# A change to a kernel

A Trainium2 kernel in raw Bass. Each change is traced through the code before it is run; then its result is given, and at the end why.

## The kernel

This version passes the check below. Parts that the changes do not touch are left out, as marked.

~~~python
from contextlib import ExitStack
import concourse.bass as bass
from concourse import mybir
F32 = mybir.dt.float32
F32R = mybir.dt.float32r
U32 = mybir.dt.uint32
ALU = mybir.AluOpType
ACT = mybir.ActivationFunctionType
AX = mybir.AxisListType
P = 128
D = 512
NT = 16
NB = 8
NL = 2
SLOTS = NL * NB
LAST = 2 * SLOTS - 1
RING = 15
XR = 5
EPS = 1e-5
LOWEST = -3e38
SEMS = """axn oxn fxn at ft ah fh al fl nba nbf nga ngf nea nef npa npf nca ncf q0 q1 q2 qe0 qe1 qe2 sw0 sw1 sw2 rc0 rc1 rc2 rs0 rs1
rs2 ra0 ra1 ra2 rh0 rh1 rh2 rl0 rl1 rl2 vt ve st0 st1 st2 st3 sa m mz ml mt mc md0 md1 b ex sel pq pv oe0 oe1 xc
# ... lines 23 to 26 left out
    def __init__(self, e):
        self.e, self.passed = e, {}
    def wait_ge(self, sem, value):
        if value > self.passed.get(id(sem), 0):
            self.passed[id(sem)] = value
            self.e.wait_ge(sem, value)
def hybrid_block_kernel(nc, x_in, wqa, woa, wqb, wob, wg, wb, wl, bias_in, trig_in, kmask_in, krow_in, iden_in,
                        mask_in, iota_in, sums, mid, out):
    with ExitStack() as ctx:
        def sb(name, shape, dt):
            return ctx.enter_context(nc.sbuf_tensor(name, shape, dt))
        def pb(name, shape):
            return ctx.enter_context(nc.psum_tensor(name, shape, F32))
        X = sb("X", [P, 2 * XR, D], F32)
# ... lines 41 to 45 left out
        WG = sb("WG", [P, 4, 272], F32R)
# ... lines 47 to 51 left out
        XH = sb("XH", [P, 4, D], F32R)
        XL = sb("XL", [P, 4, D], F32R)
        Qf = sb("Qf", [P, 6, 256], F32)
        Qs = sb("Qs", [P, 5, 256], F32)
        R = sb("R", [P, 9, 256], F32R)
        Rh = sb("Rh", [P, 4, 256], F32R)
        QK = sb("QK", [P, 4, 1536], F32R)
        V = sb("V", [P, 2, 2, 8, 32], F32)
        PT = sb("PT", [P, RING, 512], F32)
        EF = sb("EF", [P, 2, 2, 2, 128], F32)
        ND = sb("ND", [P, 2, 2, 2, 128], F32)
        Lc = sb("Lc", [P, 128], F32)
        OH = sb("OH", [P, 4, 2, 128], F32R)
        OL = sb("OL", [P, 4, 2, 128], F32R)
# ... lines 66 to 83 left out
        LH = sb("LH", [P, 256], F32R)
        LL = sb("LL", [P, 256], F32R)
# ... lines 86 to 92 left out
        def queries(p, k):
            return QK[0:k, p % 4, 0:1024].rearrange("r (j q t) -> r j q t", j=4, q=2)
        def keys(p, k):
            return QK[0:k, p % 4, 1024:1536].rearrange("r (a q t) -> r a q t", a=2, q=2)
        SA = [pb(f"SA{i}", [P, 512]) for i in range(2)]
        SB = [pb(f"SB{i}", [P, 512]) for i in range(2)]
        T = [pb(f"T{i}", [P, 512]) for i in range(4)]
        S = {name: ctx.enter_context(nc.semaphore("s_" + name)) for name in SEMS.split()}
        def cols(dram, c, n):
            return dram[c * P:(c + 1) * P, 0:n]
        NL_ = Qs[:, 0:4, :].rearrange("p (o q) (j t) -> p o q j t", o=2, j=2)
# ... lines 104 to 117 left out
        def place(k):
            return k + 5 if 8 <= k < 12 else k - 4 if 12 <= k < 17 else k
# ... lines 120 to 136 left out
        def xi(c, n):
            return n % 2 + 2 * int(c == "f" or n // 2 == 1)
        def xt(n):
            return 2 * (n // 2 % XR) + n % 2
        def chunks(b):
            return slice(2 * b, 2 * b + 2) if b < 2 else slice(4, 5)
        def roped(b):
            return R[:, 2 * b:2 * b + 2, :] if b < 2 else R[:, 8:9, :]
        def trigs(i, b):
            return trig[:, i, :].unsqueeze(1).to_broadcast([P, 2 if b < 2 else 1, 256])
# ... lines 147 to 174 left out
        def normalise(e, w, h):
# ... lines 176 to 178 left out
            d = ND[:, 1, :, :, :].rearrange("p q j t -> p (q j t)")
            e.tensor_tensor(n, n, d, ALU.mult).then_inc(S["mu"], 1)
        def out_low(e, w, h):
            s, G = divmod(h, 2)
            w.wait_ge(S["oh"], h + 1)
            w.wait_ge(S["om"], 2 * s)
            w.wait_ge(S["ol"], h)
            c = slice(2 * G, 2 * G + 2)
            e.tensor_tensor(OL[:, c, :, :].rearrange("p j q t -> p q j t"), ND[:, 0, :, :, :],
                            OH[:, c, :, :].rearrange("p j q t -> p q j t").bitcast(F32),
                            ALU.subtract).then_inc(S["ol"], 1)
        block = ctx.enter_context(nc.Block())
        @block.sync
        def _(e):
# ... lines 193 to 222 left out
            def xq(h, q):
                w.wait_ge(S[f"oe{q}"], h + 1)
                e.dma_start(NL_[1:P:2, 0, q, :, :], EF[0:P:2, 1, q, :, :]).then_inc(S[f"xq{q}"], 16)
                e.dma_start(NL_[0:P:2, 1, q, :, :], EF[1:P:2, 0, q, :, :]).then_inc(S[f"xq{q}"], 16)
# ... lines 227 to 230 left out
            def rr(h):
                w.wait_ge(S["rd"], 16 * (h + 1))
                w.wait_ge(S["mu"], h)
                for o in range(2):
                    e.dma_start(ND[o:P:2, 1, :, :, :].rearrange("p q j t -> p (q j t)"), sums.rearrange(
# ... lines 236 to 248 left out
            def load(k):
                e.dma_start(wland[k], wch[k][0]).then_inc(S[f"wl{k}"], 16)
# ... lines 251 to 307 left out
            xl(15); st(52, 0); st(53, 0); st(52, 2); st(53, 2); xc(24); st(54, 0); st(54, 2); st(54, 1); rd(24)
            sw(14, 2); rr(24); st(55, 0); st(55, 1); st(55, 2); sw(14, 0); xc(25); rd(25); sw(14, 1); rr(25)
            st(56, 1); store(22); store(23); st(57, 1); st(56, 0); st(57, 0); st(56, 2); st(57, 2); xc(26)
            st(58, 0); st(58, 2); st(58, 1); rd(26); sw(15, 2); rr(26); st(59, 0); st(59, 1); st(59, 2)
            sw(15, 0); xc(27); rd(27); rr(27); sw(15, 1); st(60, 1); store(24); store(25); st(61, 1); st(60, 0)
            st(61, 0); st(60, 2); st(61, 2); xc(28); st(62, 0); st(62, 2); st(62, 1); rd(28); rr(28); st(63, 0)
            st(63, 1); st(63, 2); xc(29); rd(29); store(26); rr(29); store(27); xc(30); rd(30); rr(30); xq(31, 0); xq(31, 1)
            store(28); store(29); store(30); store(31)
            for i in range(4):
                w.wait_ge(S[f"out{i}"], 16 * (2 * NT // 4))
        @block.tensor
        def _(e):
            w = Waits(e)
            def front(c, n, t, free):
                w.wait_ge(S[c + "xn"], n + 1)
                w.wait_ge(S["c_id"], 16)
                if free[0]:
                    w.wait_ge(S[free[0]], free[1] + 1)
                for k in range(4):
                    ins = e.transpose(t[:, k * P:(k + 1) * P], xn[:, int(c == "f"), k * P:(k + 1) * P], iden[:, :])
                ins.then_inc(S[c + "t"], 1)
            def warm(n, c=256):
                w.wait_ge(S["vinit"], 1)
                for i in range(n):
                    e.matmul(SB[1][:, 0:c], V[:, 0, 0, 0:4, :].rearrange("p g d -> p (g d)"),
                             V[:, :, :, :, :].rearrange("p s o g d -> p (s o g d)")[:, 0:c], start=True, stop=True,
                             skip_group_check=True)
            def qkv(s, b, k, t, free=("", 0)):
                weight(w, k if s < NB else 17 + k)
                w.wait_ge(S["al"], 2 * s + 2)
                if free[0]:
                    w.wait_ge(S[free[0]], free[1] + 1)
                for i in range(2):
                    o = t[:, i * 256:(i + 1) * 256]
                    r = slice(2, 4) if s == 1 else slice(0, 2)
                    xh, xl = XH[:, r, k * P:(k + 1) * P], XL[:, r, k * P:(k + 1) * P]
                    c = slice((2 * b + i) * P, (2 * b + i + 1) * P)
                    e.matmul(o, WQh[:, k, c], xh, start=(k == 0 and i == 0), stop=False, skip_group_check=True)
                    e.matmul(o, WQh[:, k, c], xl, start=False, stop=False, skip_group_check=True)
                    ins = e.matmul(o, WQl[:, k, c], xh, start=False, stop=(k == 3), skip_group_check=True)
                if k == 3:
                    ins.then_inc(S[f"q{b}"], 1)
            def vT(s, t, free):
                w.wait_ge(S["qe2"], s + 1)
                if free[0]:
                    w.wait_ge(S[free[0]], free[1] + 1)
# ... lines 354 to 356 left out
            def A(p, i):
                s, gg = divmod(p, 4)
                k = 6 * p + i
                w.wait_ge(S[f"st{gg}"], 48 * (s + 1))
                w.wait_ge(S["m"], k - 1)
                t = SA[k % 2]
                if i >= 2:
                    e.matmul(t[:, :], queries(p, 96)[:, i - 2, 1, :], QK[0:96, gg, 1024:1536], start=True, stop=True,
                             skip_group_check=True).then_inc(S["sa"], 1)
                    return
                for j in range(2):
                    ins = e.matmul(t[:, j * 256:(j + 1) * 256].rearrange("p (a k) -> p a k", a=2),
                                   queries(p, 96)[:, 2 * i + j, 0, :], keys(p, 96)[:, :, 0, :], start=True, stop=True,
                                   skip_group_check=True)
                ins.then_inc(S["sa"], 1)
            def M2(p, t, free):
                w.wait_ge(S["m"], 6 * p + 6)
                w.wait_ge(S["mz"], 1)
                if free[0]:
                    w.wait_ge(S[free[0]], free[1] + 1)
                e.transpose(t[:, 0:128], nm[:, p % 2, :, :].rearrange("p r m -> p (r m)"), iden[:, :]).then_inc(S["mt"], 1)
            def B(u, i):
                p, k = u // 2, 3 * u + i
                w.wait_ge(S[f"md{p % 2}"], 32 * (p // 2 + 1))
                w.wait_ge(S["kr"], 4)
                w.wait_ge(S["ex"], k - 1)
                e.matmul(SB[k % 2][:, :].rearrange("p (j q) -> p j q", j=4), keys(p, 100)[:, u % 2, i // 2, :],
                         queries(p, 100)[:, :, min(i, 1), :], start=True, stop=True,
                         skip_group_check=True).then_inc(S["b"], 1)
            def PV(h, t0, free0, t1, free1):
                s, G = divmod(h, 2)
                w.wait_ge(S["ex"], 12 * h + 12)
                w.wait_ge(S["sel"], 8 * h + 8)
                w.wait_ge(S["ve"], s + 1)
                w.wait_ge(S["vinit"], 1)
                for free in (free0, free1):
                    if free[0]:
                        w.wait_ge(S[free[0]], free[1] + 1)
                for i in range(3):
                    for c in range(4):
                        u = 4 * h + c
                        ins = e.matmul((t0 if i == 0 else t1)[32 * c:32 * c + 32, :], V[:, s % 2, i // 2, 4 * G + c, :],
                                       PT[:, (3 * u + i) % RING, :], start=(i < 2), stop=(i != 1), skip_group_check=True)
                    if i == 0:
                        ins.then_inc(S["pq"], 1)
                ins.then_inc(S["pv"], 1)
            def oM(n, k, t, free=("", 0)):
                weight(w, 4 + k if n < NT else 21 + k)
                if n // 2 == SLOTS - 1 and k > 1:
                    w.wait_ge(S["nlo"], n % 2 + 1)
                else:
                    w.wait_ge(S["ol"], 2 * (n // 2) + 1 + k // 2)
                if free[0]:
                    w.wait_ge(S[free[0]], free[1] + 1)
                h, low = OH[:, k, n % 2, :], OL[:, k, n % 2, :]
                e.matmul(t[:, :], h, WOh[:, k, :], start=(k == 0), stop=False, skip_group_check=True)
                e.matmul(t[:, :], h, WOl[:, k, :], start=False, stop=False, skip_group_check=True)
                ins = e.matmul(t[:, :], low, WOh[:, k, :], start=False, stop=(k == 3), skip_group_check=True)
                if k == 3:
                    ins.then_inc(S["om"], 1)
            def fA(n, k, t, free=("", 0)):
                weight(w, 8 + k)
                w.wait_ge(S["fl"], n + 1)
                if free[0]:
                    w.wait_ge(S[free[0]], free[1] + 1)
                e.matmul(t[:, 0:272], XH[:, 2 + n % 2, k * P:(k + 1) * P], WG[:, k, :], start=(k == 0), stop=False,
                         skip_group_check=True)
                ins = e.matmul(t[:, 136:272], XL[:, 2 + n % 2, k * P:(k + 1) * P], WG[:, k, 0:136], start=False,
                               stop=(k == 3), skip_group_check=True)
                if k == 3:
                    ins.then_inc(S["fA"], 1)
            def fB(n, k, t, free=("", 0)):
                weight(w, 12 + k)
                w.wait_ge(S["fl"], n + 1)
                if free[0]:
                    w.wait_ge(S[free[0]], free[1] + 1)
                xh, xl = XH[:, 2 + n % 2, k * P:(k + 1) * P], XL[:, 2 + n % 2, k * P:(k + 1) * P]
                e.matmul(t[:, :], xh, WBh[:, k, :], start=(k == 0), stop=False, skip_group_check=True)
                e.matmul(t[:, :], xh, WBl[:, k, :], start=False, stop=False, skip_group_check=True)
                ins = e.matmul(t[:, :], xl, WBh[:, k, :], start=False, stop=False, skip_group_check=True)
                if k == 3:
                    ins.then_inc(S["fb"], 1)
# ... lines 439 to 592 left out
            B(113, 0); fB(24, 2, T[2]); B(113, 1); A(58, 3); qkv(15, 1, 2, T[0]); A(58, 4); B(113, 2)
            qkv(15, 1, 3, T[0]); fW(12, T[1], ("ve", 15)); fB(24, 3, T[2]); fB(25, 0, T[3], ("ml", 57))
            A(58, 5); B(114, 0); fB(25, 1, T[3]); fC(24, T[2]); B(114, 1); B(114, 2); M2(58, T[0], ("qe1", 15))
            A(59, 0); A(59, 1); fB(25, 2, T[3]); B(115, 0); fB(25, 3, T[3]); fC(25, T[3]); B(115, 1); A(59, 2)
            oM(26, 0, T[1], ("ll", 12)); B(115, 2); oM(26, 1, T[1]); A(59, 3); A(59, 4)
            oM(27, 0, T[2], ("fx", 24)); B(116, 0); A(59, 5); B(116, 1); oM(26, 2, T[1]); oM(27, 1, T[2])
            oM(26, 3, T[1]); B(116, 2); oM(27, 2, T[2]); M2(59, T[0], ("ml", 58)); B(117, 0)
            PV(28, T[3], ("fx", 25), T[1], ("ox", 26)); oM(27, 3, T[2]); B(117, 1); A(60, 0); A(60, 1)
            B(117, 2); B(118, 0); B(118, 1); A(60, 2); A(60, 3); front("f", 26, T[0], ("ml", 59)); B(118, 2)
            B(119, 0); A(60, 4); front("f", 27, T[3], ("oe0", 28)); A(60, 5); A(61, 0); B(119, 1); B(119, 2)
            fA(26, 0, T[2], ("ox", 27)); fA(26, 1, T[2]); M2(60, T[1], ("oe1", 28)); A(61, 1); fA(26, 2, T[2])
            fA(26, 3, T[2]); fB(26, 0, T[0], ("fl", 26)); A(61, 2); fA(27, 0, T[3], ("fl", 27)); fA(27, 1, T[3])
            fA(27, 2, T[3]); fA(27, 3, T[3]); A(61, 3); PV(29, T[1], ("ml", 60), T[2], ("fg", 26)); A(61, 4)
            A(61, 5); B(120, 0); fB(26, 1, T[0]); B(120, 1); A(62, 0); fB(26, 2, T[0]); B(120, 2); A(62, 1)
            M2(61, T[3], ("fg", 27)); fW(13, T[2], ("oe1", 29)); B(121, 0); A(62, 2); fB(26, 3, T[0]); B(121, 1)
            A(62, 3); B(121, 2); fB(27, 0, T[1], ("oe0", 29)); A(62, 4); fC(26, T[0]); fB(27, 1, T[1]); A(62, 5)
            B(122, 0); B(122, 1); A(63, 0); fB(27, 2, T[1]); B(122, 2); M2(62, T[3], ("ml", 61)); A(63, 1)
            B(123, 0); fB(27, 3, T[1]); fC(27, T[1]); B(123, 1); A(63, 2); oM(28, 0, T[2], ("ll", 13))
            B(123, 2); oM(28, 1, T[2]); A(63, 3); A(63, 4); oM(29, 0, T[0], ("fx", 26)); B(124, 0); A(63, 5)
            B(124, 1); oM(29, 1, T[0]); oM(28, 2, T[2]); oM(28, 3, T[2]); B(124, 2); oM(29, 2, T[0])
            M2(63, T[3], ("ml", 62)); B(125, 0); B(125, 1); PV(30, T[1], ("fx", 27), T[2], ("ox", 28)); oM(29, 3, T[0])
            B(125, 2); B(126, 0); front("f", 28, T[3], ("ml", 63)); B(126, 1); B(126, 2); B(127, 0); B(127, 1)
            B(127, 2); fA(28, 0, T[0], ("ox", 29)); fA(28, 1, T[0]); fA(28, 2, T[0]); fA(28, 3, T[0])
            PV(31, T[1], ("oe0", 30), T[3], ("fl", 28)); front("f", 29, T[0], ("fg", 28))
            fB(28, 0, T[2], ("oe1", 30)); fB(28, 1, T[2]); fB(28, 2, T[2]); fA(29, 0, T[1], ("oe0", 31)); fA(29, 1, T[1])
            fA(29, 2, T[1]); fA(29, 3, T[1]); fB(28, 3, T[2]); oM(30, 0, T[3], ("oe1", 31)); oM(30, 1, T[3])
            oM(30, 2, T[3]); oM(30, 3, T[3]); oM(31, 0, T[1], ("fg", 29)); oM(31, 1, T[1]); oM(31, 2, T[1])
            oM(31, 3, T[1]); fB(29, 0, T[0], ("fl", 29)); front("f", 30, T[3], ("ox", 30)); fW(14, T[1], ("ox", 31))
            fB(29, 1, T[0]); fA(30, 0, T[1], ("ll", 14)); fA(30, 1, T[1]); fA(30, 2, T[1]); fA(30, 3, T[1])
            fB(29, 2, T[0]); front("f", 31, T[3], ("fl", 30)); fB(29, 3, T[0]); fC(28, T[2])
            fA(31, 0, T[3], ("fl", 31)); fA(31, 1, T[3]); fA(31, 2, T[3]); fA(31, 3, T[3]); fC(29, T[0])
            fB(30, 0, T[2], ("fx", 28)); fB(30, 1, T[2]); fB(30, 2, T[2]); fB(30, 3, T[2])
            fB(31, 0, T[0], ("fx", 29)); fB(31, 1, T[0]); fW(15, T[1], ("fg", 30)); fB(31, 2, T[0]); fB(31, 3, T[0])
            fC(30, T[2]); fC(31, T[0])
        @block.scalar
        def _(e):
            w = Waits(e)
            def copy(dst, src):
                return e.activation(dst, src, ACT.Copy)
            def high(c, n, t):
                w.wait_ge(S[c + "t"], n + 1)
                x_free(w, c, n)
                copy(XH[:, xi(c, n), :], t[:, :]).then_inc(S[c + "h"], 1)
# ... lines 636 to 670 left out
            def mc(p, t):
                w.wait_ge(S["mt"], p + 1)
                w.wait_ge(S[f"md{p % 2}"], 32 * (p // 2))
                copy(mT[:, p % 2, 0, :], t[0:16, 0:128]).then_inc(S["mc"], 1)
            def mr(p):
                w.wait_ge(S["mc"], p + 1)
                w.wait_ge(S["b"], 6 * p - 18)
                e.dma_start(QK[96:98, p % 4, 0:1024].bitcast(F32),
                            mT[:, p % 2, 0, :].bitcast(F32)).then_inc(S[f"md{p % 2}"], 16)
                w.wait_ge(S["ml"], p + 1)
                e.dma_start(QK[98:100, p % 4, 0:1024].bitcast(F32),
                            mT[:, p % 2, 1, :].bitcast(F32)).then_inc(S[f"md{p % 2}"], 16)
            def ex(u, i):
                k = 3 * u + i
                w.wait_ge(S["b"], k + 1)
                if k >= RING:
                    w.wait_ge(S["pv"], (k - RING) // 12 + 1)
                elif k < 6:
                    w.wait_ge(S["wlv"], 4)
                else:
                    w.wait_ge(S["wlp"], k - 5)
                e.activation(PT[:, k % RING, :], SB[k % 2][:, :], ACT.Exp, scale=0.25).then_inc(S["ex"], 1)
            def oe(h, q, t):
                w.wait_ge(S["pv" if q else "pq"], h + 1)
                w.wait_ge(S["xc"], 16 * h)
                w.wait_ge(S["lc"], 16 * h)
                w.wait_ge(S["kr"], 4)
                if h == LAST:
                    for b in range(3):
                        w.wait_ge(S[f"ra{b}"], SLOTS)
                else:
                    w.wait_ge(S["ol"], h)
                src = t[:, :].rearrange("p (j o t) -> p o j t", j=2, o=2)
                copy(EF[:, :, q, :, :], src)
                if h == LAST:
                    copy(NL_[:, :, q, :, :], src).then_inc(S[f"oe{q}"], 1)
                else:
                    copy(ND[:, 0, q, :, :], src[:, 0, :, :]).then_inc(S[f"oe{q}"], 1)
            def oh(h):
                s, G = divmod(h, 2)
                w.wait_ge(S["mu"], h + 1)
                w.wait_ge(S["om"], 2 * s)
                copy(OH[:, 2 * G:2 * G + 2, :, :].rearrange("p j q t -> p q j t"),
                     ND[:, 0, :, :, :]).then_inc(S["oh"], 1)
            def hq(h, q):
                s, G = divmod(h, 2)
                w.wait_ge(S["nmu"], q + 1)
                w.wait_ge(S["om"], 2 * s)
                copy(OH[:, 2 * G:2 * G + 2, q, :], NL_[:, 0, q, :, :]).then_inc(S["nhi"], 1)
            def norm(c, n):
                f, i, t = int(c == "f"), n % 2, xt(n)
                w.wait_ge(S["np" + c], n + 1)
                w.wait_ge(S[c + "t"], n)
                e.activation(nb[:, f, i:i + 1], nme[:, f, i:i + 1], ACT.Identity,
                             scale=rs[:, f, i:i + 1]).then_inc(S["nc" + c], 1)
                w.wait_ge(S["nc" + c], n + 1)
                e.activation(xn[:, f, :], X[:, t, :], ACT.Identity, bias=nb[:, f, i:i + 1],
                             scale=rs[:, f, i:i + 1]).then_inc(S[c + "xn"], 1)
            def krows():
                w.wait_ge(S["c_kr"], 16)
                for n in range(4):
                    copy(QK[96:100, n, 1024:1536],
                         ND[96:100, 0, :, :, :].rearrange("r q j t -> r (q j t)")).then_inc(S["kr"], 1)
            def fe(n, t):
                w.wait_ge(S["fA"], n + 1)
                w.wait_ge(S["wt"], n // 2)
                copy(glo[:, n % 2, :], t[:, 0:136]).then_inc(S["fe"], 1)
            def gate_exp(s):
                w.wait_ge(S["mi"], 2 * s + 2)
                w.wait_ge(S["tw"], s)
                for i in range(2):
                    e.activation(gx[:, i:i + 1], mx[:, i, 0:1], ACT.Exp, bias=mx[:, i, 1:2], scale=-1.0).then_inc(
                        S["gx"], 1)
                copy(mif[:, :, :], mi[:, :, 0:2]).then_inc(S["mif"], 1)
                w.wait_ge(S["gx"], 2 * s + 2)
                e.activation(gn[:, :], gx[:, :], ACT.Copy, bias=0.5, scale=0.5).then_inc(S["gn"], 1)
            def gw(s):
                w.wait_ge(S["w0"], s + 1)
                for i in range(2):
                    ins = e.activation(wsel[:, i, 1:2], gx[:, i:i + 1], ACT.Identity, scale=wsel[:, i, 0:1])
                ins.then_inc(S["w1"], 1)
            def lora_high(s, t):
                w.wait_ge(S["wt"], s + 1)
                w.wait_ge(S["fC"], 2 * s)
                copy(LH[:, :], t[:, 0:256]).then_inc(S["wh"], 1)
# ... lines 756 to 786 left out
            for s in range(4, 12):
# ... lines 788 to 794 left out
                norm("f", 2 * s - 4); ex(8 * s - 2, 0); qe(s + 1, 2, T[3]); ex(8 * s - 2, 1)
                norm("f", 2 * s - 3); high("f", 2 * s - 4, T[1]); ex(8 * s - 2, 2); ex(8 * s - 1, 0)
                high("f", 2 * s - 3, T[3])
                if s == 9:
                    wh(24)
                mc(4 * s, T[2]); ex(8 * s - 1, 1); ex(8 * s - 1, 2); fe(2 * s - 4, T[1]); mr(4 * s)
                qe(s + 1, 0, T[0]); fe(2 * s - 3, T[1]); oh(2 * s - 2); gate_exp(s - 2); gw(s - 2)
                oe(2 * s - 1, 1, T[2]); ex(8 * s, 0); oe(2 * s - 1, 0, T[0]); ex(8 * s, 1); ex(8 * s, 2)
                ve(s + 1, T[2]); mc(4 * s + 1, T[0]); ex(8 * s + 1, 0); mr(4 * s + 1); rh(s + 1, 2)
                if s == 6:
                    wh(17)
                ex(8 * s + 1, 1); ex(8 * s + 1, 2)
                if s == 6:
                    wh(18)
                lora_high(s - 2, T[2]); qe(s + 1, 1, T[1]); norm("a", 2 * s + 4); ex(8 * s + 2, 0)
                mc(4 * s + 2, T[1]); rh(s + 1, 0)
                if s == 6:
                    wh(19)
                ex(8 * s + 2, 1)
                if s == 6:
                    wh(20)
                mr(4 * s + 2); ex(8 * s + 2, 2); high("a", 2 * s + 4, T[2]); ex(8 * s + 3, 0); oh(2 * s - 1)
                ex(8 * s + 3, 1); norm("a", 2 * s + 5); ex(8 * s + 3, 2); high("a", 2 * s + 5, T[3])
                ex(8 * s + 4, 0); ex(8 * s + 4, 1); rh(s + 1, 1); mc(4 * s + 3, T[3]); mr(4 * s + 3)
                ex(8 * s + 4, 2); oe(2 * s, 0, T[1]); oe(2 * s, 1, T[2]); ex(8 * s + 5, 0); ex(8 * s + 5, 1)
            ex(93, 2); norm("f", 20); norm("a", 28); ex(94, 0); qe(13, 2, T[3]); ex(94, 1); norm("f", 21)
            high("f", 20, T[0]); ex(94, 2); ex(95, 0); high("f", 21, T[2]); mc(48, T[3]); ex(95, 1); ex(95, 2)
            fe(20, T[0]); mr(48); qe(13, 0, T[1]); oh(22); fe(21, T[3]); gate_exp(10); oe(23, 1, T[1]); gw(10)
            ex(96, 0); oe(23, 0, T[0]); ex(96, 1); ex(96, 2); rh(13, 2); ve(13, T[0]); mc(49, T[1]); ex(97, 0)
            rh(13, 0); mr(49); ex(97, 1); ex(97, 2); lora_high(10, T[0]); qe(13, 1, T[3]); ex(98, 0); ex(98, 1)
            mc(50, T[3]); ex(98, 2); high("a", 28, T[0]); mr(50); ex(99, 0); oh(23); ex(99, 1); norm("a", 29)
            ex(99, 2); ex(100, 0); high("a", 29, T[0]); ex(100, 1); rh(13, 1); ex(100, 2); mc(51, T[1]); mr(51)
            oe(24, 0, T[0]); oe(24, 1, T[2]); ex(101, 0); ex(101, 1); norm("a", 30); ex(101, 2); norm("f", 22)
            qe(14, 2, T[1]); ex(102, 0); ex(102, 1); norm("f", 23); high("f", 22, T[3]); ex(102, 2); ex(103, 0)
            high("f", 23, T[2]); mc(52, T[1]); ex(103, 1); ex(103, 2); mr(52); fe(22, T[3]); qe(14, 0, T[0])
            oh(24); fe(23, T[1]); gate_exp(11); oe(25, 1, T[0]); gw(11); ex(104, 0); oe(25, 0, T[3]); ex(104, 1)
            ex(104, 2); rh(14, 2); ve(14, T[3]); mc(53, T[0]); ex(105, 0); rh(14, 0); ex(105, 1); mr(53)
            ex(105, 2); lora_high(11, T[3]); qe(14, 1, T[1]); ex(106, 0); ex(106, 1); mc(54, T[1]); ex(106, 2)
            high("a", 30, T[3]); mr(54); ex(107, 0); norm("a", 31); ex(107, 1); oh(25); ex(107, 2); rh(14, 1)
            ex(108, 0); high("a", 31, T[3]); ex(108, 1); ex(108, 2); mc(55, T[0]); mr(55); oe(26, 0, T[3])
            oe(26, 1, T[2]); ex(109, 0); ex(109, 1); ex(109, 2); norm("f", 24); qe(15, 2, T[0]); ex(110, 0)
            ex(110, 1); norm("f", 25); high("f", 24, T[1]); ex(110, 2); ex(111, 0); high("f", 25, T[2])
            mc(56, T[0]); ex(111, 1); ex(111, 2); fe(24, T[1]); mr(56); qe(15, 0, T[3]); oh(26); fe(25, T[0])
            gate_exp(12); oe(27, 1, T[3]); gw(12); ex(112, 0); oe(27, 0, T[1]); ex(112, 1); ex(112, 2)
            rh(15, 2); ve(15, T[1]); mc(57, T[3]); ex(113, 0); rh(15, 0); mr(57); ex(113, 1); ex(113, 2)
            lora_high(12, T[1]); qe(15, 1, T[0]); ex(114, 0); ex(114, 1); mc(58, T[0]); ex(114, 2); ex(115, 0)
            mr(58); oh(27); ex(115, 1); ex(115, 2); ex(116, 0); ex(116, 1); rh(15, 1); ex(116, 2); mc(59, T[0])
            mr(59); oe(28, 0, T[3]); oe(28, 1, T[1]); ex(117, 0); ex(117, 1); ex(117, 2); norm("f", 26)
            ex(118, 0); ex(118, 1); norm("f", 27); high("f", 26, T[0]); ex(118, 2); ex(119, 0)
            high("f", 27, T[3]); ex(119, 1); ex(119, 2); mc(60, T[1]); fe(26, T[2]); mr(60); fe(27, T[3])
            oh(28); gate_exp(13); oe(29, 1, T[2]); gw(13); ex(120, 0); oe(29, 0, T[1]); ex(120, 1); ex(120, 2)
            mc(61, T[3]); lora_high(13, T[2]); ex(121, 0); mr(61); ex(121, 1); ex(121, 2); ex(122, 0)
            ex(122, 1); ex(122, 2); mc(62, T[3]); ex(123, 0); mr(62); ex(123, 1); ex(123, 2); oh(29); ex(124, 0)
            ex(124, 1); ex(124, 2); mc(63, T[3]); mr(63); ex(125, 0); oe(30, 0, T[1]); ex(125, 1)
            oe(30, 1, T[2]); norm("f", 28); ex(125, 2); ex(126, 0); ex(126, 1); high("f", 28, T[3]); ex(126, 2)
            ex(127, 0); ex(127, 1); ex(127, 2); fe(28, T[0]); norm("f", 29); oe(31, 0, T[1]); oe(31, 1, T[3])
            high("f", 29, T[0]); oh(30); hq(31, 0); fe(29, T[1]); gate_exp(14); hq(31, 1); gw(14); norm("f", 30)
            high("f", 30, T[3]); lora_high(14, T[1]); norm("f", 31); fe(30, T[1]); high("f", 31, T[3])
            fe(31, T[3]); gate_exp(15); gw(15); lora_high(15, T[1])
        @block.vector
        def _(e):
            w = Waits(e)
            def split_low_v(k):
                split_low(e, w, k)
            def low(c, n, t):
                w.wait_ge(S[c + "h"], n + 1)
                x_free(w, c, n)
                e.tensor_tensor(XL[:, xi(c, n), :], t[:, :], XH[:, xi(c, n), :].bitcast(F32),
                                ALU.subtract).then_inc(S[c + "l"], 1)
            def stats(c, n):
                f, i, t = int(c == "f"), n % 2, xt(n)
                s = n // 2
                if c == "f":
                    w.wait_ge(S["ox"], n + 1)
                elif n < 2:
                    w.wait_ge(S[f"x0_{n}"], 16)
                elif s < XR:
                    w.wait_ge(S[f"x{s}"], 16)
                else:
                    w.wait_ge(S[f"xl{s % 2}"], 16 * ((s - XR) // 2 + 1))
                e.bn_stats(st6[:, f, i, :], X[:, t, :]).then_inc(S["nb" + c], 1)
                w.wait_ge(S["nb" + c], n + 1)
                e.bn_aggr(mv[:, f, i, :], st6[:, f, i, :]).then_inc(S["ng" + c], 1)
                w.wait_ge(S["ng" + c], n + 1)
                w.wait_ge(S["np" + c], n - 1)
                w.wait_ge(S[c + "xn"], n - 1)
                e.tensor_scalar(nme[:, f, i:i + 1], mv[:, f, i, 0:1], -1.0, None, ALU.mult)
                e.tensor_scalar(ve_[:, f, i:i + 1], mv[:, f, i, 1:2], EPS, None, ALU.add).then_inc(S["ne" + c], 1)
            def Am(p, i):
                k = 6 * p + i
                w.wait_ge(S["sa"], k + 1)
                w.wait_ge(S["mz"], 1)
                if i == 0:
                    w.wait_ge(S["mt"], p - 1)
                w.wait_ge(S["c_mask"], 16)
                n = 128 if i < 2 else 256
                for j in range(512 // n):
                    a, h, q = (j % 2, 2 * i + j // 2, 0) if i < 2 else (j, i - 2, 1)
                    x = SA[k % 2][:, j * n:(j + 1) * n]
                    ins = e.tensor_tensor_reduce(x, x, mask[:, 256 - n:256], 1.0, LOWEST, ALU.add, ALU.max,
                                                 nm[:, p % 2, 0, 8 * a + 2 * h + q:8 * a + 2 * h + q + 1])
                ins.then_inc(S["m"], 1)
            def ml(p, t):
                w.wait_ge(S["mc"], p + 1)
                e.tensor_tensor(mT[:, p % 2, 1, :], t[0:16, 0:128], mT[:, p % 2, 0, :].bitcast(F32),
                                ALU.subtract).then_inc(S["ml"], 1)
# ... lines 901 to 908 left out
            def rp(h):
                w.wait_ge(S["lc"], 16 * (h + 1))
                e.reciprocal(Lc[:, :], Lc[:, :]).then_inc(S["rp"], 1)
            def rq(h, q):
                w.wait_ge(S[f"xq{q}"], 32)
                e.reciprocal(NL_[:, 1, q, :, :], NL_[:, 1, q, :, :]).then_inc(S["rp"], 1)
            def mq(h, q):
                w.wait_ge(S["rp"], h + 1 + q)
                e.tensor_tensor(NL_[:, 0, q, :, :], NL_[:, 0, q, :, :], NL_[:, 1, q, :, :], ALU.mult).then_inc(S["nmu"], 1)
            def lq(h, q):
                G = h % 2
                w.wait_ge(S["nhi"], q + 1)
                e.tensor_tensor(OL[:, 2 * G:2 * G + 2, q, :], NL_[:, 0, q, :, :],
                                OH[:, 2 * G:2 * G + 2, q, :].bitcast(F32), ALU.subtract).then_inc(S["nlo"], 1)
            def mu(h):
                normalise(e, w, h)
            def ol(h):
                out_low(e, w, h)
            def ox(n, t):
                w.wait_ge(S["om"], n + 1)
                e.tensor_tensor(X[:, xt(n), :], t[:, :], X[:, xt(n), :], ALU.add).then_inc(S["ox"], 1)
            def fE(n, t):
                w.wait_ge(S["fe"], n + 1)
                e.tensor_tensor(glo[:, n % 2, :], t[:, 136:272], glo[:, n % 2, :], ALU.add).then_inc(S["fg"], 1)
            def fG(s):
                w.wait_ge(S["fg"], 2 * s + 2)
                w.wait_ge(S["w1"], s)
                for i in range(2):
                    e.max(mx[:, i, :], glo[:, i, 128:136]).then_inc(S["mx"], 1)
                for i in range(2):
                    w.wait_ge(S["mx"], 2 * s + i + 1)
                    e.max_index(mi[:, i, :], mx[:, i, :], glo[:, i, 128:136]).then_inc(S["mi"], 1)
            def gr(s):
                w.wait_ge(S["gn"], s + 1)
                e.reciprocal(wsel[:, :, 0], gn[:, :]).then_inc(S["w0"], 1)
                w.wait_ge(S["c_iota"], 16)
                w.wait_ge(S["mif"], s + 1)
                w.wait_ge(S["wf"], s)
                e.tensor_tensor(tw.rearrange("p i k x -> p (i k) x"), iota[:, :].unsqueeze(1).to_broadcast([P, 4, 8]),
                                mif.rearrange("p i k -> p (i k)").unsqueeze(2).to_broadcast([P, 4, 8]),
                                ALU.is_equal).then_inc(S["te"], 1)
            def lora_low(s, t):
                w.wait_ge(S["wh"], s + 1)
                w.wait_ge(S["fC"], 2 * s)
                e.tensor_tensor(LL[:, :], t[:, 0:256], LH[:, :].bitcast(F32), ALU.subtract).then_inc(S["ll"], 1)
            def fx(n, t):
                w.wait_ge(S["fC"], n + 1)
                w.wait_ge(S["xb"], n + 1)
                e.tensor_tensor(X[:, xt(n), :], t[:, :], X[:, xt(n), :], ALU.add).then_inc(S["fx"], 1)
# ... lines 958 to 967 left out
            Am(6, 0); Am(6, 1); Am(6, 2); ml(5, T[0]); Am(6, 3); Am(6, 4); rp(1); Am(6, 5); rl(2, 2)
            ml(6, T[1]); Am(7, 0); Am(7, 1); Am(7, 2); low("a", 6, T[2]); Am(7, 3); Am(7, 4); stats("a", 9)
            Am(7, 5); low("a", 7, T[3]); ox(0, T[1]); stats("f", 0); ml(7, T[3]); ox(1, T[0]); stats("f", 1)
            Am(8, 0); Am(8, 1); rp(2); Am(8, 2); Am(8, 3); Am(8, 4); low("f", 0, T[1]); Am(8, 5); Am(9, 0)
            low("f", 1, T[3]); ml(8, T[2]); Am(9, 1); fE(0, T[1]); Am(9, 2); Am(9, 3); Am(9, 4); fE(1, T[1])
            fG(0); gr(0); Am(9, 5); Am(10, 0); Am(10, 1); Am(10, 2); ml(9, T[0]); rp(3); Am(10, 3); rl(3, 2)
            Am(10, 4); lora_low(0, T[2]); Am(10, 5); fx(0, T[3]); ml(10, T[1]); Am(11, 0); Am(11, 1)
            low("a", 8, T[2]); fx(1, T[0]); Am(11, 2); Am(11, 3); Am(11, 4); Am(11, 5); low("a", 9, T[3])
            ox(2, T[1]); stats("f", 2); ml(11, T[3]); stats("a", 10); stats("a", 11); ox(3, T[0]); stats("f", 3)
            Am(12, 0); Am(12, 1); rp(4); Am(12, 2); Am(12, 3); Am(12, 4); Am(12, 5); low("f", 2, T[1])
            Am(13, 0); low("f", 3, T[3]); ml(12, T[2]); Am(13, 1); fE(2, T[1]); Am(13, 2); Am(13, 3); Am(13, 4)
            fE(3, T[1]); Am(13, 5); fG(1); gr(1); Am(14, 0); Am(14, 1); Am(14, 2); ml(13, T[0]); rp(5)
            Am(14, 3); rl(4, 2); Am(14, 4); lora_low(1, T[2]); Am(14, 5); fx(2, T[3]); ml(14, T[1]); Am(15, 0)
            Am(15, 1); low("a", 10, T[2]); fx(3, T[0]); Am(15, 2); Am(15, 3); Am(15, 4); Am(15, 5)
            low("a", 11, T[3]); ox(4, T[1]); stats("f", 4); ml(15, T[3])
            for s in range(4, 12):
                ox(2 * s - 3, T[0]); stats("f", 2 * s - 3); Am(4 * s, 0); Am(4 * s, 1); rp(2 * s - 2)
                Am(4 * s, 2); Am(4 * s, 3); Am(4 * s, 4); Am(4 * s, 5); low("f", 2 * s - 4, T[1])
                Am(4 * s + 1, 0); low("f", 2 * s - 3, T[3]); ml(4 * s, T[2]); Am(4 * s + 1, 1)
                fE(2 * s - 4, T[1]); Am(4 * s + 1, 2); Am(4 * s + 1, 3); stats("a", 2 * s + 4)
                fE(2 * s - 3, T[1]); fG(s - 2); Am(4 * s + 1, 4); gr(s - 2); Am(4 * s + 1, 5); Am(4 * s + 2, 0)
                stats("a", 2 * s + 5); Am(4 * s + 2, 1); ml(4 * s + 1, T[0]); Am(4 * s + 2, 2); rp(2 * s - 1)
                Am(4 * s + 2, 3); rl(s + 1, 2); lora_low(s - 2, T[2]); Am(4 * s + 2, 4); Am(4 * s + 2, 5)
                ml(4 * s + 2, T[1]); fx(2 * s - 4, T[3]); Am(4 * s + 3, 0); Am(4 * s + 3, 1)
                fx(2 * s - 3, T[0]); Am(4 * s + 3, 2); Am(4 * s + 3, 3); Am(4 * s + 3, 4)
                low("a", 2 * s + 4, T[2]); low("a", 2 * s + 5, T[3]); Am(4 * s + 3, 5); ox(2 * s - 2, T[1])
                ml(4 * s + 3, T[3]); stats("f", 2 * s - 2)
            stats("a", 28); stats("a", 29); ox(21, T[0]); stats("f", 21); Am(48, 0); Am(48, 1); rp(22)
            Am(48, 2); Am(48, 3); Am(48, 4); Am(48, 5); low("f", 20, T[0]); Am(49, 0); low("f", 21, T[2])
            ml(48, T[3]); Am(49, 1); fE(20, T[0]); Am(49, 2); Am(49, 3); Am(49, 4); fE(21, T[3]); Am(49, 5)
            fG(10); gr(10); Am(50, 0); Am(50, 1); Am(50, 2); ml(49, T[1]); rp(23); Am(50, 3); rl(13, 2)
            lora_low(10, T[0]); Am(50, 4); Am(50, 5); fx(20, T[2]); ml(50, T[3]); Am(51, 0); Am(51, 1)
            low("a", 28, T[0]); fx(21, T[1]); Am(51, 2); Am(51, 3); Am(51, 4); Am(51, 5); low("a", 29, T[0])
            ox(22, T[2]); stats("a", 30); ml(51, T[1]); stats("f", 22); stats("a", 31); ox(23, T[3])
            stats("f", 23); Am(52, 0); Am(52, 1); rp(24); Am(52, 2); Am(52, 3); Am(52, 4); Am(52, 5)
            low("f", 22, T[3]); Am(53, 0); low("f", 23, T[2]); ml(52, T[1]); Am(53, 1); Am(53, 2); fE(22, T[3])
            Am(53, 3); Am(53, 4); fE(23, T[1]); fG(11); gr(11); Am(53, 5); Am(54, 0); Am(54, 1); Am(54, 2)
            ml(53, T[0]); rp(25); Am(54, 3); rl(14, 2); lora_low(11, T[3]); Am(54, 4); Am(54, 5); fx(22, T[2])
            ml(54, T[1]); Am(55, 0); Am(55, 1); low("a", 30, T[3]); fx(23, T[0]); Am(55, 2); Am(55, 3)
            Am(55, 4); Am(55, 5); low("a", 31, T[3]); ox(24, T[2]); stats("f", 24); ml(55, T[0]); ox(25, T[1])
            stats("f", 25); Am(56, 0); Am(56, 1); rp(26); Am(56, 2); Am(56, 3); Am(56, 4); Am(56, 5)
            low("f", 24, T[1]); Am(57, 0); low("f", 25, T[2]); ml(56, T[0]); Am(57, 1); fE(24, T[1]); Am(57, 2)
            Am(57, 3); Am(57, 4); fE(25, T[0]); Am(57, 5); fG(12); gr(12); Am(58, 0); Am(58, 1); Am(58, 2)
            ml(57, T[3]); rp(27); Am(58, 3); rl(15, 2); lora_low(12, T[1]); Am(58, 4); Am(58, 5); fx(24, T[2])
            Am(59, 0); ml(58, T[0]); Am(59, 1); fx(25, T[3]); Am(59, 2); Am(59, 3); Am(59, 4); Am(59, 5)
            ox(26, T[1]); stats("f", 26); ml(59, T[0]); ox(27, T[2]); stats("f", 27); Am(60, 0); Am(60, 1)
            rp(28); Am(60, 2); Am(60, 3); Am(60, 4); low("f", 26, T[0]); Am(60, 5); Am(61, 0)
            low("f", 27, T[3]); ml(60, T[1]); Am(61, 1); fE(26, T[2]); Am(61, 2); Am(61, 3); fE(27, T[3])
            fG(13); gr(13); Am(61, 4); Am(61, 5); Am(62, 0); Am(62, 1); ml(61, T[3]); Am(62, 2)
            lora_low(13, T[2]); rp(29); Am(62, 3); Am(62, 4); fx(26, T[0]); Am(62, 5); Am(63, 0); Am(63, 1)
            ml(62, T[3]); fx(27, T[1]); Am(63, 2); Am(63, 3); Am(63, 4); Am(63, 5); ox(28, T[2]); stats("f", 28)
            ml(63, T[3]); ox(29, T[0]); stats("f", 29); rp(30); low("f", 28, T[3]); fE(28, T[0]); low("f", 29, T[0])
            rq(31, 0); mq(31, 0); lq(31, 0); fE(29, T[1]); fG(14); rq(31, 1); mq(31, 1); gr(14); lq(31, 1)
            ox(30, T[3]); stats("f", 30); ox(31, T[1]); stats("f", 31); low("f", 30, T[3]); lora_low(14, T[1])
            fE(30, T[1]); low("f", 31, T[3]); fx(28, T[2]); fE(31, T[3]); fG(15); fx(29, T[0]); gr(15)
            lora_low(15, T[1]); fx(30, T[2]); fx(31, T[0])
        @block.gpsimd
        def _(e):
            w = Waits(e)
            def power(c, n, m=1):
                f, i = int(c == "f"), n % 2
                w.wait_ge(S["ne" + c], n + m)
                w.wait_ge(S[c + "xn"], n + m - 2)
                e.tensor_tensor(rs[:, f, i:i + m], ve_[:, f, i:i + m], half[:, 0:m], ALU.pow).then_inc(S["np" + c], m)
            def addbias(n):
                w.wait_ge(S["c_bias"], 16)
                w.wait_ge(S["fxn"], n + 1)
                t = xt(n)
                e.tensor_tensor(X[:, t, :], X[:, t, :], bias[:, :], ALU.add).then_inc(S["xb"], 1)
            def causal(u, i):
                k = 3 * u + i
                blk = PT[:, k % RING, :].rearrange("p (j q) -> p j q", j=4)
                w.wait_ge(S["ex"], k + 1)
                e.affine_select(out=blk, in_=blk, compare_op=ALU.is_ge, fill=0.0, base=0,
                                pattern=[[0, 4], [1, 128]], channel_multiplier=-1).then_inc(S["sel"], 1)
# ... lines 1043 to 1048 left out
            def rl(s, b):
                rope_rl(e, w, s, b)
            def mu(h):
                normalise(e, w, h)
            def ol(h):
                out_low(e, w, h)
            def gt(s):
                w.wait_ge(S["te"], s + 1)
                w.wait_ge(S["w1"], s + 1)
                t4 = tw.rearrange("p i k x -> p (i k) x")
                e.tensor_tensor(t4, t4, wsel.rearrange("p i k -> p (i k)").unsqueeze(2).to_broadcast([P, 4, 8]),
                                ALU.mult).then_inc(S["tw"], 1)
            def fH(s):
                w.wait_ge(S["tw"], s + 1)
                w.wait_ge(S["wt"], s)
                e.tensor_tensor(wf[:, :, :], tw[:, :, 0, :], tw[:, :, 1, :], ALU.add).then_inc(S["wf"], 1)
                w.wait_ge(S["wf"], s + 1)
                lo = glo[:, :, 0:128].rearrange("p i (a r) -> p i a r", r=16)
                e.tensor_tensor(lo, lo, wf[:, :, :].unsqueeze(3).to_broadcast([P, 2, 8, 16]),
                                ALU.mult).then_inc(S["lw"], 1)
# ... lines 1069 to 1095 left out
            rl(3, 1); causal(20, 0); causal(20, 2); power("a", 10, 2); causal(21, 0); power("f", 2, 2)
            causal(21, 2); addbias(2); causal(22, 0); addbias(3); causal(22, 2); causal(23, 0); rs_(4, 2); mu(4)
            causal(23, 2); ol(4); rc(4, 0); rc(4, 2); rs_(4, 0); ra(4, 2); gt(1); ra(4, 0); fH(1); causal(24, 0)
            causal(24, 2); causal(25, 0); rl(4, 0); causal(25, 2); rc(4, 1); causal(26, 0); mu(5); rs_(4, 1)
            causal(26, 2); ol(5); causal(27, 0); ra(4, 1); causal(27, 2); causal(28, 0); rl(4, 1); causal(28, 2)
            causal(29, 0); power("f", 4, 2)
            for s in range(4, 12):
                if s == 9:
# ... lines 1104 to 1106 left out
                if s == 9:
                    split_low_p(23)
                addbias(2 * s - 4); addbias(2 * s - 3); causal(8 * s - 3, 2); causal(8 * s - 2, 0)
                if s == 9:
                    split_low_p(24)
                causal(8 * s - 2, 2); causal(8 * s - 1, 0); causal(8 * s - 1, 2); mu(2 * s - 2); rs_(s + 1, 2)
                ol(2 * s - 2); rc(s + 1, 0); rc(s + 1, 2); ra(s + 1, 2); rs_(s + 1, 0); gt(s - 2)
                power("a", 2 * s + 4, 2); fH(s - 2); ra(s + 1, 0); causal(8 * s, 0); causal(8 * s, 2)
                if s == 6:
                    split_low_p(17)
# ... lines 1117 to 1119 left out
                if s == 6:
                    split_low_p(19)
                rs_(s + 1, 1); mu(2 * s - 1)
                if s == 6:
                    split_low_p(20)
                ol(2 * s - 1); causal(8 * s + 2, 0); causal(8 * s + 2, 2); causal(8 * s + 3, 0); ra(s + 1, 1)
                causal(8 * s + 3, 2); rl(s + 1, 0); rl(s + 1, 1); causal(8 * s + 4, 0); causal(8 * s + 4, 2)
                causal(8 * s + 5, 0); power("f", 2 * s - 2, 2)
            power("a", 28, 2); causal(93, 2); addbias(20); causal(94, 0); addbias(21); causal(94, 2)
            causal(95, 0); rs_(13, 2); mu(22); causal(95, 2); ol(22); rc(13, 0); rc(13, 2); rs_(13, 0)
            ra(13, 2); gt(10); ra(13, 0); fH(10); causal(96, 0); causal(96, 2); causal(97, 0); rl(13, 0)
            causal(97, 2); rc(13, 1); causal(98, 0); mu(23); rs_(13, 1); causal(98, 2); causal(99, 0); ol(23)
            ra(13, 1); causal(99, 2); causal(100, 0); rl(13, 1); causal(100, 2); power("a", 30, 2)
            causal(101, 0); power("f", 22, 2); causal(101, 2); addbias(22); causal(102, 0); addbias(23)
            causal(102, 2); causal(103, 0); rs_(14, 2); causal(103, 2); mu(24); ol(24); rc(14, 0); rc(14, 2)
            rs_(14, 0); ra(14, 2); gt(11); ra(14, 0); fH(11); causal(104, 0); causal(104, 2); causal(105, 0)
            rl(14, 0); causal(105, 2); rc(14, 1); causal(106, 0); rs_(14, 1); causal(106, 2); ra(14, 1); mu(25)
            causal(107, 0); ol(25); causal(107, 2); rl(14, 1); causal(108, 0); causal(108, 2); causal(109, 0)
            power("f", 24, 2); causal(109, 2); addbias(24); causal(110, 0); addbias(25); causal(110, 2)
            causal(111, 0); rs_(15, 2); mu(26); causal(111, 2); ol(26); rc(15, 0); rc(15, 2); rs_(15, 0)
            ra(15, 2); gt(12); ra(15, 0); fH(12); causal(112, 0); causal(112, 2); causal(113, 0); rl(15, 0)
            causal(113, 2); rc(15, 1); causal(114, 0); mu(27); rs_(15, 1); causal(114, 2); causal(115, 0)
            ol(27); ra(15, 1); causal(115, 2); causal(116, 0); rl(15, 1); causal(116, 2); causal(117, 0)
            power("f", 26, 2); causal(117, 2); addbias(26); causal(118, 0); addbias(27); causal(118, 2)
            causal(119, 0); causal(119, 2); mu(28); ol(28); gt(13); fH(13); causal(120, 0); causal(120, 2)
            causal(121, 0); causal(121, 2); causal(122, 0); causal(122, 2); causal(123, 0); mu(29)
            causal(123, 2); ol(29); causal(124, 0); causal(124, 2); power("f", 28)
            causal(125, 0); causal(125, 2); power("f", 29); causal(126, 0); causal(126, 2); causal(127, 0)
            causal(127, 2); addbias(28); addbias(29); mu(30); ol(30); gt(14); fH(14); power("f", 30); power("f", 31)
            addbias(30); addbias(31); gt(15); fH(15)
_IN = ["x", "wqa", "woa", "wqb", "wob", "wg", "wb", "wl", "bias", "trig", "kmask", "krow", "iden", "mask", "iota"]
def kernel(L0_attn_a_x, L0_attn_a_w_qkv, L0_attn_a_w_o, L0_attn_b_wq, L0_attn_b_wk, L0_attn_b_wv,
           L0_attn_b_wo, L0_ffn_gate_w, L0_ffn_base_w, L0_ffn_base_b, L0_ffn_lora_A, L0_ffn_lora_B):
    import numpy as np
    import concourse.bacc as bacc
    from concourse.bass_utils import run_bass_kernel_spmd
    def lay(w):
        w = np.asarray(w)
        q = w[:, 0:512].reshape(512, 4, 2, 4, 8, 2).transpose(0, 3, 1, 2, 4, 5).reshape(512, 512)
        return np.ascontiguousarray(np.concatenate([q, w[:, 512:768]], axis=1))
    def lay_o(w):
        w = np.asarray(w).reshape(2, 4, 2, 2, 16, 512).transpose(0, 2, 1, 4, 3, 5)
        return np.ascontiguousarray(w.reshape(512, 512))
    f = np.float32
    freq = f(1.0) / f(10000.0) ** (np.arange(0, 16, 2, dtype=f) / f(16))
    ang = np.arange(256, dtype=f)[None, :] * freq[:, None]
    c, s = np.cos(ang).astype(f), np.sin(ang).astype(f)
    trig = np.stack([np.stack([c, c], axis=1), np.stack([-s, s], axis=1)], axis=2)
    trig = np.broadcast_to(trig[None, None], (4, 2, 8, 2, 2, 256))
    kmask = np.broadcast_to(np.eye(2, dtype=f)[None, :, None, None, :], (4, 2, 8, 2, 2))
    krow = np.broadcast_to(-np.eye(2, dtype=f)[None, :, :, None], (2, 2, 2, 256))
    tri = np.where(np.arange(128)[None, :] > np.arange(128)[:, None], f(-1e30), f(0))
    arrays = {
        "x": np.ascontiguousarray(np.asarray(L0_attn_a_x).reshape(2048, 512)),
        "wqa": lay(L0_attn_a_w_qkv),
        "woa": lay_o(L0_attn_a_w_o),
        "wqb": lay(np.concatenate([np.asarray(L0_attn_b_wq), np.asarray(L0_attn_b_wk),
                                   np.asarray(L0_attn_b_wv)], axis=1)),
        "wob": lay_o(L0_attn_b_wo),
        "wg": np.ascontiguousarray(np.concatenate([np.asarray(L0_ffn_lora_A).reshape(128, 512).T,
                                                   np.asarray(L0_ffn_gate_w).T], axis=1)),
        "wb": np.ascontiguousarray(np.asarray(L0_ffn_base_w).T),
        "wl": np.ascontiguousarray(np.asarray(L0_ffn_lora_B).transpose(0, 2, 1).reshape(128, 512)),
        "bias": np.ascontiguousarray(np.broadcast_to(np.asarray(L0_ffn_base_b)[None, :], (128, 512))),
        "trig": np.ascontiguousarray(trig.reshape(128, 512)),
        "kmask": np.ascontiguousarray(kmask.reshape(128, 2)),
        "krow": np.ascontiguousarray(krow.reshape(4, 512)),
        "iden": np.eye(128, dtype=f),
        "mask": np.ascontiguousarray(np.concatenate([np.zeros((128, 128), f), tri], axis=1)),
        "iota": np.ascontiguousarray(np.broadcast_to(np.arange(8, dtype=f)[None, :], (128, 8))),
    }
    nc = bacc.Bacc("TRN2", target_bir_lowering=False, num_devices=1, dynamic_dma_scratch_size=2048)
    args = [nc.dram_tensor("in_" + n, arrays[n].shape, mybir.dt.from_np(arrays[n].dtype),
                           kind="ExternalInput").ap() for n in _IN]
    out = nc.dram_tensor("out_0", (2048, 512), F32, kind="ExternalOutput").ap()
    sums = nc.dram_tensor("sums", (16, 1024), F32, kind="Internal").ap()
    mid = nc.dram_tensor("mid", (2048, 512), F32, kind="Internal").ap()
    hybrid_block_kernel(nc, *args, sums, mid, out)
    r = run_bass_kernel_spmd(nc, [{"in_" + n: a for n, a in arrays.items()}], core_ids=[0])
    return r.results[0]["out_0"].reshape(8, 256, 512)
~~~

## The check

Each version is built for the chip and then run in the instruction-level simulator with its race detector on. The run must end, and the outputs must be finite and agree with the reference within bounds. A version can fail by a data race, a semaphore race, a deadlock, NaN or inf, wrong values, a read of memory that it has not written, or a refusal by the build. The simulator fills memory that was never written with NaN and refuses most reads of bytes that still belong to an earlier tile.

## Change 1, to the kernel above

~~~diff
--- before.py
+++ after.py
@@ -326,10 +326,10 @@
                 for k in range(4):
                     ins = e.transpose(t[:, k * P:(k + 1) * P], xn[:, int(c == "f"), k * P:(k + 1) * P], iden[:, :])
                 ins.then_inc(S[c + "t"], 1)
-            def warm(n, c=256):
+            def warm(n, c=256, t=SB[1]):
                 w.wait_ge(S["vinit"], 1)
                 for i in range(n):
-                    e.matmul(SB[1][:, 0:c], V[:, 0, 0, 0:4, :].rearrange("p g d -> p (g d)"),
+                    e.matmul(t[:, 0:c], V[:, 0, 0, 0:4, :].rearrange("p g d -> p (g d)"),
                              V[:, :, :, :, :].rearrange("p s o g d -> p (s o g d)")[:, 0:c], start=True, stop=True,
                              skip_group_check=True)
             def qkv(s, b, k, t, free=("", 0)):
@@ -611,7 +611,8 @@
             B(123, 2); oM(28, 1, T[2]); A(63, 3); A(63, 4); oM(29, 0, T[0], ("fx", 26)); B(124, 0); A(63, 5)
             B(124, 1); oM(29, 1, T[0]); oM(28, 2, T[2]); oM(28, 3, T[2]); B(124, 2); oM(29, 2, T[0])
             M2(63, T[3], ("ml", 62)); B(125, 0); B(125, 1); PV(30, T[1], ("fx", 27), T[2], ("ox", 28)); oM(29, 3, T[0])
-            B(125, 2); B(126, 0); front("f", 28, T[3], ("ml", 63)); B(126, 1); B(126, 2); B(127, 0); B(127, 1)
+            warm(1, t=SA[0]); B(125, 2); warm(1, t=SA[0]); B(126, 0); warm(2, t=SA[0]); front("f", 28, T[3], ("ml", 63))
+            B(126, 1); warm(1, t=SA[0]); B(126, 2); B(127, 0); warm(1, t=SA[0]); B(127, 1)
             B(127, 2); fA(28, 0, T[0], ("ox", 29)); fA(28, 1, T[0]); fA(28, 2, T[0]); fA(28, 3, T[0])
             PV(31, T[1], ("oe0", 30), T[3], ("fl", 28)); front("f", 29, T[0], ("fg", 28))
             fB(28, 0, T[2], ("oe1", 30)); fB(28, 1, T[2]); fB(28, 2, T[2]); fA(29, 0, T[1], ("oe0", 31)); fA(29, 1, T[1])
@@ -845,11 +846,11 @@
             oh(28); gate_exp(13); oe(29, 1, T[2]); gw(13); ex(120, 0); oe(29, 0, T[1]); ex(120, 1); ex(120, 2)
             mc(61, T[3]); lora_high(13, T[2]); ex(121, 0); mr(61); ex(121, 1); ex(121, 2); ex(122, 0)
             ex(122, 1); ex(122, 2); mc(62, T[3]); ex(123, 0); mr(62); ex(123, 1); ex(123, 2); oh(29); ex(124, 0)
-            ex(124, 1); ex(124, 2); mc(63, T[3]); mr(63); ex(125, 0); oe(30, 0, T[1]); ex(125, 1)
+            ex(124, 1); ex(124, 2); mc(63, T[3]); mr(63); oe(30, 0, T[1]); ex(125, 0); ex(125, 1)
             oe(30, 1, T[2]); norm("f", 28); ex(125, 2); ex(126, 0); ex(126, 1); high("f", 28, T[3]); ex(126, 2)
             ex(127, 0); ex(127, 1); ex(127, 2); fe(28, T[0]); norm("f", 29); oe(31, 0, T[1]); oe(31, 1, T[3])
-            high("f", 29, T[0]); oh(30); hq(31, 0); fe(29, T[1]); gate_exp(14); hq(31, 1); gw(14); norm("f", 30)
-            high("f", 30, T[3]); lora_high(14, T[1]); norm("f", 31); fe(30, T[1]); high("f", 31, T[3])
+            high("f", 29, T[0]); oh(30); hq(31, 0); fe(29, T[1]); hq(31, 1); gate_exp(14); norm("f", 30)
+            gw(14); high("f", 30, T[3]); lora_high(14, T[1]); norm("f", 31); fe(30, T[1]); high("f", 31, T[3])
             fe(31, T[3]); gate_exp(15); gw(15); lora_high(15, T[1])
         @block.vector
         def _(e):
@@ -1017,8 +1018,8 @@
             lora_low(13, T[2]); rp(29); Am(62, 3); Am(62, 4); fx(26, T[0]); Am(62, 5); Am(63, 0); Am(63, 1)
             ml(62, T[3]); fx(27, T[1]); Am(63, 2); Am(63, 3); Am(63, 4); Am(63, 5); ox(28, T[2]); stats("f", 28)
             ml(63, T[3]); ox(29, T[0]); stats("f", 29); rp(30); low("f", 28, T[3]); fE(28, T[0]); low("f", 29, T[0])
-            rq(31, 0); mq(31, 0); lq(31, 0); fE(29, T[1]); fG(14); rq(31, 1); mq(31, 1); gr(14); lq(31, 1)
-            ox(30, T[3]); stats("f", 30); ox(31, T[1]); stats("f", 31); low("f", 30, T[3]); lora_low(14, T[1])
+            rq(31, 0); mq(31, 0); lq(31, 0); fE(29, T[1]); rq(31, 1); mq(31, 1); ox(30, T[3]); lq(31, 1)
+            stats("f", 30); fG(14); ox(31, T[1]); gr(14); stats("f", 31); low("f", 30, T[3]); lora_low(14, T[1])
             fE(30, T[1]); low("f", 31, T[3]); fx(28, T[2]); fE(31, T[3]); fG(15); fx(29, T[0]); gr(15)
             lora_low(15, T[1]); fx(30, T[2]); fx(31, T[0])
         @block.gpsimd
~~~

### Trace

1. The hunks, in order.
- H1: `warm` takes a target `t`, default `SB[1]`. Earlier calls are unchanged.
- H2: TensorE gains six matmuls into PSUM `SA[0][:, 0:256]` around `B(125, 2)` to `B(127, 1)`. They read `V[:, 0, 0, 0:4, :]` and the first 256 columns of flattened `V` (s=0, o=0). They increment nothing.
- H3a: ScalarE runs `oe(30, 0, T[1])` before `ex(125, 0)` (pq, xc, lc, ol, b, ex).
- H3b: `hq(31, 1)` moves before `gate_exp(14)`, and `norm("f", 30)` before `gw(14)` (nmu, nhi, mi, gn, w0, w1, npf).
- H4: the VectorE tail becomes rq(31,1), mq(31,1), ox(30), lq(31,1), stats(30), fG(14), ox(31), gr(14), stats(31) (om, ox, fg, mx, te, nef).

2. H2, `SA[0]`: is the last reader done? `A(63, i)` has k=378..383, so `SA[0]` is last written at k=382 and read and written in place by `Am(63, 4)`, which raises m to 383. `M2(63)` precedes the first new warm and has `w.wait_ge(S["m"], 6 * p + 6)` = 384, so all of `Am(63, ·)` has completed. No later `A` or `Am` exists, so nothing reads the garbage. The Trainium skill (PSUM — Partial Sum Buffer) says `first_mm` clears bits only in the bank of the output, and `SA[0]` is a full 512-column bank with no open group.

3. H2, the `V` read. `PV(30)` (s=15) waits ve ≥ 16, so every `ve` write is complete, slot 0 included. `vinit` is waited inside `warm`. The operands are fp32 SBUF, [128,128] and [128,256], with a PSUM output. The neighbours `B` and `front` keep their waits and write other banks.

4. H3a: can `oe(30, 0)` be reached without `ex(125, 0)`? It waits pq ≥ 31 from `PV(30)`, which needs ex ≥ 372 (ex(123,2), k=371) and sel ≥ 248, both earlier. Ahead of `PV(30)` on TensorE:
- `B(125, 0)`, k=375, needs ex ≥ 374 (ex(124,1)) and md0 from `mr(62)`.
- `B(125, 1)`, k=376, needs ex ≥ 375, given by ex(124,2), k=374.

Both are issued before the moved `oe`. `PV(30)` also needs fx ≥ 28 and ox ≥ 29; `fx(27)` and `ox(28)` depend on `fC(27)` and `oM(28,3)`, earlier still. The wait ol ≥ 30 comes from GpSimd `ol(29)`, which follows `causal(123, 2)` and needs `oh(29)`, already issued. The lines behind xc ≥ 480 and lc ≥ 480 are left out; on the sync queue `xc(29); rd(29)` follow only `st(63, ·)`. The move creates no cycle. `ex` then `oe` touch `PT`/`SB` against `EF`/`ND`/`T[1]`, so the swap shares no memory.

5. H3b/H4, liveness of the tail, walked in order.
- ScalarE `hq(31,0)` needs nmu ≥ 1 from `mq(31,0)`; `fe(29)` needs fA ≥ 30.
- `hq(31,1)` needs nmu ≥ 2. VectorE reaches `mq(31,1)` after `lq(31,0)` (nhi ≥ 1) and `fE(29)` (fe ≥ 30), both supplied before `hq(31,1)`. `rq(31,1)` needs xq1 ≥ 32, after `oe(31,1)`.
- `ox(30)` needs om ≥ 31. `oM(30, 0)` waits oe1 ≥ 32, and ol ≥ 31 from GpSimd `ol(30)`, ahead of `gt(14)`, needing `oh(30)`, ahead of `hq`. `oM(30, 2..3)` wait nlo ≥ 1 from `lq(31,0)`. Ahead on TensorE, `fA(29)` needs fl ≥ 30 from `low("f", 29)`. All are available.
- `lq(31,1)` needs nhi ≥ 2 from `hq(31,1)`, which now precedes the blocking `gate_exp(14)`.

6. Continuing the chain.
- `stats("f", 30)` waits ox ≥ 31, npf ≥ 29, fxn ≥ 29, all met, and raises nef to 31.
- `fG(14)` waits fg ≥ 30 and w1 ≥ 14 and gives mi=30, which releases `gate_exp(14)` (tw ≥ 14 from `gt(13)`): mif=15, gn=15.
- `ox(31)` needs om ≥ 32: `oM(31)` needs fg ≥ 30 and nlo ≥ 2, both done.
- `gr(14)` needs gn ≥ 15, mif ≥ 15, wf ≥ 14 and gives w0=15, te=15.

VectorE passes `gr(14)` without help from GpSimd's `gt(14)` or what follows it.

7. Does ScalarE's new order close a loop with GpSimd? ScalarE now issues `gate_exp(14); norm("f", 30); gw(14)`.
- `norm("f", 30)` begins with `w.wait_ge(S["np" + c], n + 1)`, so npf ≥ 31.
- npf count: `power("f", 26, 2)` brings it to 28, `power("f", 28)` to 29, `power("f", 29)` to 30. Only `power("f", 30)` makes 31.
- The GpSimd line is unchanged: `mu(30); ol(30); gt(14); fH(14); power("f", 30)`. So `power("f", 30)` stands behind `gt(14)`.
- `gt(14)` has `w.wait_ge(S["w1"], s + 1)`, so w1 ≥ 15.
- w1 rises once per `gw`, by `ins.then_inc(S["w1"], 1)`. `gw(0..13)` give 14; the fifteenth is `gw(14)`.
- `gw(14)` is now issued after `norm("f", 30)`. The Trainium skill (PSUM — Partial Sum Buffer) states that the ScalarE and GpSimdE queues are strict FIFO, so neither passes its blocked wait.

ScalarE waits for npf ≥ 31, which needs `gt(14)` passed, which needs w1 ≥ 15, which ScalarE gives only after that wait. `Waits` skips neither wait, since 31 and 15 exceed the earlier values 30 and 14. The old order `gw(14); norm("f", 30)` avoided this. The cycle holds on every schedule.

8. Does a data fault arrive before the stall? The moved accesses that run first:
- `ox(30)` reads `T[3]` after om ≥ 31; `front("f", 30, T[3], ("ox", 30))` waits for it.
- `hq(31,1)` writes `OH[:, 2:4, 1, :]`. `oM(30)` reads index 0; `oM(31, 2)` waits nlo ≥ 2, which follows nhi ≥ 2.
- `lq(31,1)` writes `OL[:, 2:4, 1, :]` after nhi ≥ 2, which follows om ≥ 30.
- `fG(14)` overwrites `mx` and `mi` after w1 ≥ 14, so after `gate_exp(13)` and `gw(13)`; fg ≥ 30 covers `glo`.
- `stats("f", 30)` rewrites `nme`/`ve_` slot 0 after npf ≥ 29 and fxn ≥ 29, the readers for n=28.
- `gr(14)` writes `wsel[:, :, 0]` and `tw` after gn ≥ 15 (behind tw ≥ 14) and wf ≥ 14.
- `rp` count: `mq(31,1)` waits 33, reached by 31 `rp` calls plus two `rq`, in the same order as before.

Each of these is ordered by its own wait.

9. Forecast. The new warm matmuls are closed by m ≥ 384 in `M2(63)` and ve ≥ 16 in `PV(30)`, and the moved accesses keep their ordering. The one fault found is the cycle of step 7 between ScalarE `norm("f", 30)` and GpSimd `gt(14)`, certain on every schedule. TensorE then stalls at `front("f", 30)` and the last stores never issue. The run is expected to end in deadlock.

Verdict before the run: it deadlocks (chance of passing: 2 in 100).

### Result

The version deadlocked.

~~~text
DeadlockException: Deadlock detected!
simulate(): machine quiescent with 10 timeline(s) still parked — deadlock:
  Core 0: ACT waits for PL, PL waits for ACT.
  Core 0: ACT is stuck at I-9094 (Activation, kernel.py:725): s_npf (Sem116) is 30 and must be >= 31. PL I-13583 (TensorTensor, kernel.py:1032) would add 1, but comes 4 instructions after I-13576, where PL is stuck; 1 more instruction would add to it.
  Core 0: PL is stuck at I-13576 (TensorTensor, kernel.py:1060): s_w1 (Sem187) is 14 and must be >= 15. ACT I-9099 (Activation, kernel.py:751) would add 1, but comes 3 instructions after I-9094, where ACT is stuck; 1 more instruction would add to it.
  Core 0: PE is stuck at I-6322 (EventSemaphore, just before kernel.py:327): s_fxn (Sem102) is 30 and must be >= 31. ACT I-9096 (Activation, kernel.py:728) would add 1, but comes 1 instruction after I-9094, where ACT is stuck; 1 more instruction would add to it.
  Core 0: DVE is stuck at I-12066 (EventSemaphore, just before kernel.py:863): s_fh (Sem106) is 30 and must be >= 31. ACT I-9102 (Activation, kernel.py:632) would add 1, but comes 5 instructions after I-9094, where ACT is stuck; 1 more instruction would add to it.
  C
~~~

## Trying a fix

Step 7 found this fault. ACT stands at `norm("f", 30)` with s_npf 30 of 31; PL stands at `gt(14)` with s_w1 14 of 15. `gw(14)` has to come ahead of `norm("f", 30)` again, while `hq(31, 1)` can stay ahead of `gate_exp(14)`. PE and DVE only wait behind ACT.

~~~diff
--- before.py
+++ after.py
@@ -850,6 +850,6 @@
             oe(30, 1, T[2]); norm("f", 28); ex(125, 2); ex(126, 0); ex(126, 1); high("f", 28, T[3]); ex(126, 2)
             ex(127, 0); ex(127, 1); ex(127, 2); fe(28, T[0]); norm("f", 29); oe(31, 0, T[1]); oe(31, 1, T[3])
-            high("f", 29, T[0]); oh(30); hq(31, 0); fe(29, T[1]); hq(31, 1); gate_exp(14); norm("f", 30)
-            gw(14); high("f", 30, T[3]); lora_high(14, T[1]); norm("f", 31); fe(30, T[1]); high("f", 31, T[3])
+            high("f", 29, T[0]); oh(30); hq(31, 0); fe(29, T[1]); hq(31, 1); gate_exp(14); gw(14); norm("f", 30)
+            high("f", 30, T[3]); lora_high(14, T[1]); norm("f", 31); fe(30, T[1]); high("f", 31, T[3])
             fe(31, T[3]); gate_exp(15); gw(15); lora_high(15, T[1])
         @block.vector
~~~

`gw(14)` needs w0 at 15 from `gr(14)`, which needs gn and mif from `gate_exp(14)` and, through `ox(31)`, om at 32; `oM(31)` needs only nlo at 2 and fg at 30, both earlier. So `gt(14)` passes and `power("f", 30)` follows. The remaining risk is a race that the stall hid, in the new matmuls on `SA[0]` or in the reordered vector tail; their waits appear to cover both. Chance of passing: 88 in 100.

The patched version passed the check.

The run confirms that restoring `gw(14)` ahead of `norm("f", 30)` cures the deadlock; the patched version was not run on a chip. It gives up that one reorder and adds no wait. The warm matmuls and vector order passed with it, though no run tested them alone. "has to come ahead" is false: `power("f", 30)` could precede `gt(14)`. "needs only nlo at 2 and fg at 30" omits ol ≥ 31.

## Why change 1 failed

The rule comes from the Trainium skill (PSUM — Partial Sum Buffer): ScalarE and GpSimdE queues are strict FIFO, so a blocked wait holds everything behind it. The same GpSimd line is in the original kernel, where `gw(14); norm("f", 30)` raised w1 first.

A chip would hang too, since the waits cannot be met on any schedule; not run there.

The trace in hindsight. Step 7 decided it. Step 9's TensorE stall showed at `front("f", 30)` as forecast, and VectorE stuck on fh bears out step 6: it passed `gr(14)`.

Step 4 is false in "follow only `st(63, ·)`": `xc(28)`, `st(62, ·)`, `rd(28)` and `rr(28)`, which waits mu ≥ 28, also precede `xc(29); rd(29)`.

Steps resting on left-out lines include 3 (`ve`), 4 (xc, lc) and 9 (`store`). ScalarE reaching `norm("f", 30)` settles the xc and lc doubt. The trace named no second fault, and none showed. The patched version keeps the warm matmuls, the VectorE order and the early `oe(30, 0, T[1])` and `hq(31, 1)`, which settles them for the simulator only.

To carry over. When a call that increments a semaphore is moved behind a call that waits, find the instruction on the other engine that meets that wait, and check that neither it nor anything queued ahead of it needs the moved increment, directly or through another queue. Include the queues that the diff leaves unchanged.
